# A change to a kernel

A Trainium2 kernel in raw Bass. Each change is traced through the code before it is run; then its result is given, and at the end why.

## The inputs

The reference program's inputs, by name, type and shape:

~~~text
x: float32 [16, 128, 256]
ctx_2048: float32 [16, 128, 256]
itok_BxS_0_1023: int32 [16, 128]
mask_BxS2_bk0: bool [16, 128]
L0_ffn_ln1_w: float32 [256]
L0_ffn_ln2_w: float32 [256]
L0_ffn_wq: float32 [256, 2048]
L0_ffn_wk: float32 [256, 2048]
L0_ffn_wv: float32 [256, 2048]
L0_ffn_wo: float32 [2048, 256]
L0_ffn_gate_w: float32 [16, 256]
L0_ffn_eg_w: float32 [16, 176, 256]
L0_ffn_eu_w: float32 [16, 176, 256]
L0_ffn_ed_w: float32 [16, 256, 176]
L0_ffn_sg_w: float32 [352, 256]
L0_ffn_su_w: float32 [352, 256]
L0_ffn_sd_w: float32 [256, 352]
L1_xattn_W_kvc: float32 [256, 64]
L1_xattn_W_dq: float32 [256, 96]
L1_xattn_W_uq: float32 [96, 2048]
L1_xattn_W_qr: float32 [96, 1024]
L1_xattn_W_uk: float32 [64, 2048]
L1_xattn_W_kr: float32 [64, 64]
L1_xattn_W_uv: float32 [64, 2048]
L1_xattn_W_o: float32 [2048, 256]
L1_ffn_gate_w: float32 [1024, 256]
L1_ffn_up_w: float32 [1024, 256]
L1_ffn_down_w: float32 [256, 1024]
~~~

## The kernel

This version passes the check below. Parts that the changes do not touch are left out, as marked.

~~~python
from contextlib import ExitStack
import concourse.bass as bass
from concourse import mybir
F32 = mybir.dt.float32
F32R = mybir.dt.float32r
I32 = mybir.dt.int32
U8 = mybir.dt.uint8
ALU = mybir.AluOpType
ACT = mybir.ActivationFunctionType
X_AXIS = mybir.AxisListType.X
ds = bass.ds
P = 128
BATCHES = 16
D = 256
# ... lines 15 to 17 left out
GW = GROUP * P
HEADS = 16
HD = 128
# ... lines 21 to 25 left out
def constants_and_state(nc, ctx, ins):
    e = Env()
    def sb(name, shape, dt=F32):
        return ctx.enter_context(nc.sbuf_tensor(name, shape, dt))
    e.X = sb("X", [P, BATCHES, D])
    e.stats = sb("stats", [P, BATCHES, 6])
# ... lines 32 to 37 left out
def rsqrt_steps(ve, link, var, y, t, u, last=None):
    link(ve.tensor_scalar(y.bitcast(I32), var.bitcast(I32), -0.5, 1597463007.0, ALU.mult, ALU.add))
    for n in range(3):
        link(ve.scalar_tensor_tensor(out=t, in0=y, scalar=-0.5, in1=y, op0=ALU.mult, op1=ALU.mult))
# ... lines 42 to 46 left out
def phase_a(nc, e, ins, w, mw, fw):
    HALF_TILES = BATCHES // 2
    with ExitStack() as ctx:
        def sb(name, shape, dt=F32):
            return ctx.enter_context(nc.sbuf_tensor(f"a_{name}", shape, dt))
        def sem(name):
            return ctx.enter_context(nc.semaphore(f"a_{name}"))
# ... lines 54 to 59 left out
        st, mv = sb("st", [P, BATCHES, 6]), sb("mv", [P, BATCHES, 2])
        va, rs, rr, nt, nu, nmax, sums, rec = (
            sb(n, [P, BATCHES]) for n in ("va", "rs", "rr", "nt", "nu", "nmax", "sums", "rec"))
        xn = sb("xn", [P, 2, GROUP, D])
# ... lines 64 to 66 left out
        bank = [ctx.enter_context(nc.psum_tensor(f"a_bank{i}", [P, GW], F32)) for i in range(8)]
        xT_ps, sc_ps, pT_ps, av_ps = bank[0:2], bank[2:4], bank[6:8], bank[4:6]
# ... lines 69 to 72 left out
        chain, valid_done, ln_ready, ln_out, x_turned, lnT_out = (
            sem(n) for n in ("chain", "valid_done", "ln_ready", "ln_out", "x_turned", "lnT_out"))
# ... lines 75 to 216 left out
                def link(instruction):
                    links[0] += 1
                    instruction.then_inc(chain, 1)
                    ve.wait_ge(chain, links[0])
# ... lines 221 to 290 left out
def phase_attention(nc, e, ins, w, mw, fw):
# ... lines 292 to 295 left out
    with ExitStack() as ctx:
        def sb(name, shape, dt=F32):
            return ctx.enter_context(nc.sbuf_tensor(name, shape, dt))
        def sem(name):
            return ctx.enter_context(nc.semaphore(name))
# ... lines 301 to 310 left out
        sc_ps = [ctx.enter_context(nc.psum_tensor(f"b_sc{i}", [P, GW], F32)) for i in range(2)]
# ... lines 312 to 423 left out
        def act_pass(act, it, last=False):
            for j in range(STEPS):
                S = it * STEPS + j
                for h in range(2):
                    act.wait_ge(max_done, 2 * S + h + 1)
                    for b in range(GROUP):
                        act.activation(prob[:, h, b], prob[:, h, b], ACT.Exp,
                                       bias=nmax[:, j % 2, h, b:b + 1],
# ... lines 432 to 460 left out
        def dve_pass(ve, it, first=False, last=False):
# ... lines 462 to 533 left out
        with nc.Block() as block:
            @block.sync
            def _(sp):
# ... lines 537 to 544 left out
            def _(pool):
# ... lines 546 to 550 left out
            def _(act):
# ... lines 552 to 557 left out
            def _(ve):
# ... lines 559 to 566 left out
            def _(pe):
# ... lines 568 to 573 left out
class Norm:
    def __init__(self, nc, ctx, tag, stats, banks):
        def sb(name, shape, dt=F32):
            return ctx.enter_context(nc.sbuf_tensor(f"{tag}_{name}", shape, dt))
        self.st, self.mv = stats, sb("mv", [P, BATCHES, 2])
        self.va, self.rs, self.shift = sb("va", [P, BATCHES]), sb("rs", [P, BATCHES]), sb("shift", [P, BATCHES])
        self.nt, self.nu = sb("nt", [P, BATCHES]), sb("nu", [P, BATCHES])
        self.xn = sb("xn", [P, 2, GROUP, D])
        self.banks = banks
        self.depth = len(banks) // KT
        self.chain, self.stats_done, self.ready, self.turned, self.hi_done, self.lo_done = (
            ctx.enter_context(nc.semaphore(f"{tag}_{n}")) for n in ("chain", "stats_done", "ready", "turned", "hi", "lo"))
    def bank(self, g, k):
# ... lines 587 to 591 left out
def norm_statistics(ve, n, src, eps, centred):
    links = [0]
    def link(instruction):
        links[0] += 1
        instruction.then_inc(n.chain, 1)
        ve.wait_ge(n.chain, links[0])
    for half in range(2):
        tiles = range(half * BATCHES // 2, (half + 1) * BATCHES // 2)
        c = slice(half * BATCHES // 2, (half + 1) * BATCHES // 2)
        va, rs, nt, nu, shift = (a[:, c] for a in (n.va, n.rs, n.nt, n.nu, n.shift))
# ... lines 602 to 617 left out
def norm_low(ve, n, g, hi, lo, weight=None):
# ... lines 619 to 633 left out
def norm_scalar(act, n, g, src, centred):
# ... lines 635 to 637 left out
    for b in range(GROUP):
        t = g * GROUP + b
        if centred:
            last = act.activation(n.xn[:, g % 2, b], src[:, t], ACT.Identity, scale=n.rs[:, t:t + 1],
                                  bias=n.shift[:, t:t + 1])
# ... lines 643 to 645 left out
def norm_high(act, n, g, hi, weight=None):
    act.wait_ge(n.turned, g + 1)
    for k in range(KT):
        scale = 1.0 if weight is None else weight[:, k:k + 1]
# ... lines 650 to 652 left out
def parts(pe, out, l_hi, l_lo, r_hi, r_lo, start, stop=False):
    pe.matmul(out, l_hi, r_hi, start=start, stop=False, skip_group_check=True)
    pe.matmul(out, l_hi, r_lo, start=False, stop=False, skip_group_check=True)
    return pe.matmul(out, l_lo, r_hi, start=False, stop=stop, skip_group_check=True)
# ... lines 657 to 665 left out
class MoeWeights:
    def __init__(self, nc, ctx):
        def sb(name, shape, dt=F32):
            return ctx.enter_context(nc.sbuf_tensor(f"m_{name}", shape, dt))
        self.hi = sb("hi", [P, SLOTS, WCOLS], F32R)
        self.lo = sb("lo", [P, SLOTS, SEL], F32R)
def phase_moe(nc, e, ins, mw):
# ... lines 673 to 677 left out
    with ExitStack() as ctx:
        def sb(name, shape, dt=F32):
            return ctx.enter_context(nc.sbuf_tensor(name, shape, dt))
        def sem(name):
            return ctx.enter_context(nc.semaphore(name))
# ... lines 683 to 693 left out
        inner = sb("inner", [P, 2, GW])
        in_hi = sb("in_hi", [P, RING, GW], F32R)
        in_lo = sb("in_lo", [P, RING, GW], F32R)
        bank = [ctx.enter_context(nc.psum_tensor(f"m_bank{i}", [P, GW], F32)) for i in range(8)]
        g_ps, u_ps, c_ps, o_ps = bank[0:2], bank[2:4], bank[4:6], bank[6:8]
# ... lines 699 to 710 left out
        g_done, u_done, c_done, silu_done, gated_done, inner_done = (
            sem(n) for n in ("g_done", "u_done", "c_done", "silu_done", "gated_done", "inner_done"))
        in_hid, in_lod, down_done, added = (sem(n) for n in ("in_hid", "in_lod", "down_done", "added"))
        def spread(a):
            return a.unsqueeze(2).broadcast_to([P, BATCHES, EXPERTS])
        def gate_vector(ve):
            links = [0]
            def link(instruction):
                links[0] += 1
                instruction.then_inc(g_chain, 1)
                ve.wait_ge(g_chain, links[0])
# ... lines 722 to 828 left out
        def ve_add(ve, it, i):
            S, g = it * STEPS + i, i // SLOTS
            ve.wait_ge(down_done, S + 1)
            for n in range(2):
                x = e.X[:, g * GROUP + 2 * n:g * GROUP + 2 * n + 2].rearrange("p t d -> p (t d)")
                if not (isinstance(it, int) and it == 0):
                    ve.wait_ge(added, 2 * (it * GROUPS + g) + n)
                ve.tensor_tensor(x, o_ps[n][:], x, ALU.add).then_inc(added, 1)
        def ve_pass(ve, it, first=False, last=False):
# ... lines 838 to 883 left out
        with nc.Block() as block:
            @block.sync
            def _(sp):
# ... lines 887 to 896 left out
            def _(pool):
# ... lines 898 to 900 left out
                pool.tensor_tensor(gate_parts[:, :, 1], gate[:], gate_parts[:, :, 0].bitcast(F32),
                                   ALU.subtract).then_inc(gate_split, 1)
                pool.tensor_tensor(e.X[:].rearrange("p t d -> p (t d)"), e.X[:].rearrange("p t d -> p (t d)"),
                                   e.Y[:].rearrange("p t d -> p (t d)"), ALU.add).then_inc(x_plus, 1)
# ... lines 905 to 909 left out
            def _(act):
# ... lines 911 to 918 left out
                for g in range(GROUPS):
                    act.wait_ge(cwT_done, g + 1)
                    act.activation(cwT[:, g * GW:(g + 1) * GW], cwT_ps[g][0:CW_ROWS, :], ACT.Copy).then_inc(cwT_hid, 1)
# ... lines 922 to 926 left out
            def _(ve):
# ... lines 928 to 939 left out
            def _(pe):
# ... lines 941 to 958 left out
KVC, QC, ROPE = 64, 96, 64
# ... lines 960 to 962 left out
class LatentState:
    def __init__(self, nc, ctx):
        def sb(name, shape, dt=F32):
            return ctx.enter_context(nc.sbuf_tensor(f"l_{name}", shape, dt))
        self.key = sb("key", [P, 2, BATCHES * P])
        self.val = sb("val", [P, BATCHES, 3 * KVC])
        self.mask = sb("mask", [P, BATCHES, P], F32R)
        self.wa_hi = sb("wa_hi", [QC, HEADS, P], F32R)
        self.wa_lo = sb("wa_lo", [QC, HEADS, P], F32R)
        self.wb_hi = sb("wb_hi", [QC, PAIRS, P], F32R)
        self.wb_lo = sb("wb_lo", [QC, PAIRS, P], F32R)
        self.wv_hi = sb("wv_hi", [P, PAIRS, D], F32R)
        self.wv_lo = sb("wv_lo", [P, PAIRS, D], F32R)
        self.tab = sb("tab", [P, 6, P])
def phase_latent_prepare(nc, e, ins, z, qc_hi, qc_lo):
    with ExitStack() as ctx:
        def sb(name, shape, dt=F32):
            return ctx.enter_context(nc.sbuf_tensor(f"k_{name}", shape, dt))
        def sem(name):
            return ctx.enter_context(nc.semaphore(f"k_{name}"))
# ... lines 983 to 998 left out
        bank = [ctx.enter_context(nc.psum_tensor(f"k_bank{i}", [P, GW], F32)) for i in range(8)]
# ... lines 1000 to 1011 left out
        def absorbed_parts(t, half, odd):
            cols = slice(KVC, P) if odd else slice(0, KVC)
            src = absorbed_ps[half][0:QC, :].rearrange("q (h c) -> q h c", c=KVC)[:, odd::2]
# ... lines 1015 to 1065 left out
        def act_keys(act, g):
# ... lines 1067 to 1069 left out
            act.activation(kvT, kvT_ps[:], ACT.Copy).then_inc(kvT_sb, 1)
            act.activation(z.key[0:KVC, 0, columns(g)], kvT_ps[0:KVC, :], ACT.Copy).then_inc(key_out, 1)
            act.activation(z.key[KVC:P, 1, columns(g)], kvT_ps[KVC:P, :], ACT.Copy).then_inc(key_out, 1)
            act.wait_ge(kv_done, g + 1)
            act.wait_ge(val_zero, 1)
            act.activation(z.val[:, g * GROUP:(g + 1) * GROUP, KVC:2 * KVC],
                           kv_ps[:, 0:GROUP * KVC].rearrange("p (b c) -> p b c", b=GROUP), ACT.Copy).then_inc(val_out, 1)
# ... lines 1077 to 1080 left out
        def ve_keys(ve, g):
# ... lines 1082 to 1088 left out
            ve.tensor_tensor(rot, rot, rot2, ALU.add).then_inc(r3, 1)
# ... lines 1090 to 1092 left out
        def ve_mask(ve):
# ... lines 1094 to 1098 left out
            ve.scalar_tensor_tensor(out=dist, in0=keys, scalar=LOOKBACK / 2,
                                    in1=segf[:].unsqueeze(2).broadcast_to([P, BATCHES, P]),
                                    op0=ALU.add, op1=ALU.subtract).then_inc(mask_chain, 1)
            ve.wait_ge(mask_chain, 2)
            ve.tensor_single_scalar(dist.bitcast(I32), dist.bitcast(I32), 0x7FFFFFFF, ALU.bitwise_and).then_inc(mask_chain, 1)
            ve.wait_ge(mask_chain, 3)
            ve.tensor_scalar(z.mask[:], dist, LOOKBACK / 2, -1.0e30, ALU.is_gt, ALU.mult).then_inc(masked, 1)
        with nc.Block() as block:
            @block.sync
            def _(sp):
# ... lines 1109 to 1119 left out
            def _(pool):
                links = [0]
                def link(instruction):
                    links[0] += 1
                    instruction.then_inc(pool_chain, 1)
                    pool.wait_ge(pool_chain, links[0])
# ... lines 1126 to 1128 left out
                pool.tensor_tensor(wdq_lo[:], wdq[:], wdq_hi[:].bitcast(F32), ALU.subtract).then_inc(wdq_split, 1)
# ... lines 1130 to 1138 left out
            def _(pe):
# ... lines 1140 to 1148 left out
            def _(act):
# ... lines 1150 to 1152 left out
                for half in range(2):
                    for odd in range(2):
                        out, src = absorbed_parts(z.wa_hi, half, odd)
                        act.activation(out, src, ACT.Copy).then_inc(a_hi, 1)
# ... lines 1157 to 1159 left out
                for g in range(GROUPS):
                    act.wait_ge(qc_done, g + 1)
                    act.activation(qc_hi[:, columns(g)], qc_ps[g % 2][0:QC, :], ACT.Copy).then_inc(qc_hid, 1)
# ... lines 1163 to 1168 left out
                for i in range(4):
                    act.activation(output_parts(z.wv_hi, i), wv_ps[i][:], ACT.Copy).then_inc(wv_hi, 1)
            @block.vector
            def _(ve):
                norm_statistics(ve, nrm, e.X, LN_EPS, True)
                for half in range(2):
                    for odd in range(2):
                        ve.wait_ge(a_hi, 2 * half + 2)
                        out, src = absorbed_parts(z.wa_lo, half, odd)
                        high, _ = absorbed_parts(z.wa_hi, half, odd)
                        ve.tensor_tensor(out, src, high.bitcast(F32), ALU.subtract).then_inc(a_lo, 1)
                norm_low(ve, nrm, 0, hT_hi, hT_lo)
                ve_mask(ve)
                for g in range(GROUPS):
                    ve.wait_ge(qc_hid, g + 1)
                    ve.tensor_tensor(qc_lo[:, columns(g)], qc_ps[g % 2][0:QC, :], qc_hi[:, columns(g)].bitcast(F32),
                                     ALU.subtract).then_inc(qc_lod, 1)
# ... lines 1186 to 1188 left out
                for i in range(4):
                    ve.wait_ge(wv_hi, i + 1)
                    ve.tensor_tensor(output_parts(z.wv_lo, i), wv_ps[i][:], output_parts(z.wv_hi, i).bitcast(F32),
                                     ALU.subtract).then_inc(wv_lo, 1)
def phase_latent_attention(nc, e, z, qc_hi, qc_lo):
    AHEAD = 2
    with ExitStack() as ctx:
        def sb(name, shape, dt=F32):
            return ctx.enter_context(nc.sbuf_tensor(f"t_{name}", shape, dt))
        def sem(name):
            return ctx.enter_context(nc.semaphore(f"t_{name}"))
# ... lines 1200 to 1207 left out
        bank = [ctx.enter_context(nc.psum_tensor(f"t_bank{i}", [P, GW], F32)) for i in range(8)]
# ... lines 1209 to 1213 left out
        pT_done, pT_out, pv_done, c_hid, c_lod, wo_done, added, val_in = (
            sem(n) for n in ("pT_done", "pT_out", "pv_done", "c_hid", "c_lod", "wo_done", "added", "val_in"))
# ... lines 1216 to 1255 left out
        def pe_turn(pe, it, i, h):
            S = it * PAIRS + i
            pe.wait_ge((norm_even, norm_odd)[h], S + 1)
            if h == 1:
                pe.wait_ge(pT_out, 2 * S + 1)
            elif not known_before(it, i, 1):
                pe.wait_ge(pT_out, 2 * S)
            for b in range(GROUP):
                mm = pe.transpose(pT_ps[:, b * P:(b + 1) * P], prob[:, i % 2, h, b], e.ident[:])
            mm.then_inc(pT_done, 1)
# ... lines 1266 to 1281 left out
        def pe_out(pe, it, i):
            S = it * PAIRS + i
            pe.wait_ge(c_lod, S + 1)
            if i == 0 and not known_before(it, i, 1):
                pe.wait_ge(added, 2 * it)
# ... lines 1287 to 1315 left out
        def act_turn(act, it, i, h):
            act.wait_ge(pT_done, 2 * (it * PAIRS + i) + h + 1)
            act.activation(pT[:, h], pT_ps[:], ACT.Copy).then_inc(pT_out, 1)
        def act_values(act, it, i):
            act.wait_ge(pv_done, it * PAIRS + i + 1)
            act.activation(c_hi[:, i % 2], c_ps[:], ACT.Copy).then_inc(c_hid, 1)
# ... lines 1322 to 1347 left out
        def ve_rec(ve, it, i, h):
            S = it * PAIRS + i
            ve.wait_ge(exp_done, GROUP * (2 * S + h + 1))
            ve.reciprocal(rec[:, i % 2, h], sums[:, i % 2, h]).then_inc(rec_done, 1)
# ... lines 1352 to 1354 left out
        def ve_values(ve, it, i):
            ve.wait_ge(c_hid, it * PAIRS + i + 1)
            ve.tensor_tensor(c_lo[:, i % 2], c_ps[:], c_hi[:, i % 2].bitcast(F32), ALU.subtract).then_inc(c_lod, 1)
        def ve_group_values(ve, it, first):
            if not first:
                ve.wait_ge(pv_done, it * PAIRS)
            ve.tensor_copy(val[:].rearrange("p b c -> p (b c)"),
                           z.val[:, ds(it * GROUP, GROUP)].rearrange("p b c -> p (b c)")).then_inc(val_in, 1)
        def ve_add(ve, it):
            ve.wait_ge(wo_done, it * PAIRS + PAIRS)
            for n in range(2):
                x = e.X[:, ds(it * GROUP + 2 * n, 2)].rearrange("p t d -> p (t d)")
                ve.tensor_tensor(x, wo_ps[n][:], x, ALU.add).then_inc(added, 1)
        def ve_pass(ve, it, first=False, last=False):
            for i in range(PAIRS):
                S = it * PAIRS + i
                before, ahead = shifted(it, i, -1, first, last), shifted(it, i, AHEAD, first, last)
                for h in range(2):
                    ve.wait_ge(scores_done, 2 * S + h + 1)
                    ve.tensor_reduce(nmax[:, i % 2, h], by_batch(sc_ps[h][:]), X_AXIS, ALU.max, negate=True).then_inc(max_done, 1)
# ... lines 1375 to 1386 left out
                if i == 1 and not first:
                    ve_add(ve, it - 1)
                if i >= 2 and last:
                    if i == 2:
                        ve.wait_ge(added, 2 * (GROUPS - 1))
                    early_statistics(ve, e.stats, e.X, i - 2, PAIRS - 2)
        def pool_sum(pool, it, i, h):
# ... lines 1394 to 1403 left out
            pool.tensor_tensor(q[rows, i % 2, h], q[rows, i % 2, h], rot[rows, :], ALU.add).then_inc(q_sum, 1)
# ... lines 1405 to 1413 left out
        with nc.Block() as block:
            @block.gpsimd
            def _(pool):
# ... lines 1417 to 1424 left out
            def _(act):
# ... lines 1426 to 1433 left out
            def _(ve):
# ... lines 1435 to 1439 left out
                with ve.Fori(1, GROUPS - 1) as it:
                    ve_pass(ve, it)
                ve_pass(ve, GROUPS - 1, last=True)
                ve_values(ve, GROUPS - 1, PAIRS - 1)
                ve_add(ve, GROUPS - 1)
            @block.tensor
            def _(pe):
                for i in range(AHEAD):
                    pe_rot(pe, 0, i)
                    pe_query(pe, 0, i, 0)
                    pe_query(pe, 0, i, 1)
                pe_pass(pe, 0, first=True)
                with pe.Fori(1, GROUPS - 1) as it:
                    pe_pass(pe, it)
                pe_pass(pe, GROUPS - 1, last=True)
                for h in range(2):
                    pe_turn(pe, GROUPS - 1, PAIRS - 1, h)
                pe_values(pe, GROUPS - 1, PAIRS - 1, ahead=False)
                pe_out(pe, GROUPS - 1, PAIRS - 2)
                pe_out(pe, GROUPS - 1, PAIRS - 1)
FFN = 1024
BLOCK = 32
FP8_MAX = 448.0
FP8_EPS = 1e-30
# ... lines 1464 to 1469 stand in the diff
            return ctx.enter_context(nc.sbuf_tensor(f"{tag}_{name}", shape, dt))
        n = width // BLOCK
        self.n = n
        self.top, self.scale, self.inverse = sb("top", [P, n]), sb("scale", [P, n]), sb("inverse", [P, n])
        if room is None:
            room = sb("room", [P, 2 * width])
        self.quot, self.magic = room[:, 0:width], room[:, width:2 * width]
        self.scaled, self.quotients, self.rounded, self.whole, self.restored, self.chain = (
            ctx.enter_context(nc.semaphore(f"{tag}_{s}"))
            for s in ("scaled", "quotients", "rounded", "whole", "restored", "chain"))
    def blocks(self, a):
        return a.rearrange("p (n w) -> p n w", w=BLOCK)
    def spread(self, a):
        return a.unsqueeze(2).broadcast_to([P, self.n, BLOCK])
    LINKS = 4
    def link(self, ve, at, k, instruction):
        instruction.then_inc(self.chain, 1)
        ve.wait_ge(self.chain, at * self.LINKS + k)
    def scales(self, ve, at, src):
        self.link(ve, at, 1, ve.tensor_reduce(self.top[:], self.blocks(src), X_AXIS, ALU.max, apply_absolute_value=True))
        if not (isinstance(at, int) and at == 0):
            ve.wait_ge(self.restored, at)
        self.link(ve, at, 2, ve.tensor_scalar(self.scale[:], self.top[:], 1.0 / FP8_MAX, FP8_EPS, ALU.mult, ALU.max))
        ve.reciprocal(self.inverse[:], self.scale[:]).then_inc(self.scaled, 1)
    def quotient(self, pool, at, src):
        pool.wait_ge(self.scaled, at + 1)
        pool.tensor_tensor(self.blocks(self.quot[:]), self.blocks(src), self.spread(self.inverse[:]),
                           ALU.mult).then_inc(self.quotients, 1)
    def round(self, ve, at):
        ve.wait_ge(self.quotients, at + 1)
        self.link(ve, at, 3, ve.tensor_single_scalar(self.magic[:].bitcast(I32), self.quot[:].bitcast(I32), EXPONENT,
                                                     ALU.bitwise_and))
        self.link(ve, at, 4, ve.tensor_scalar(self.magic[:], self.magic[:], FP8_LEAST, TO_EIGHTHS, ALU.max, ALU.mult))
        ve.tensor_tensor(self.quot[:], self.quot[:], self.magic[:], ALU.add).then_inc(self.rounded, 1)
    def restore(self, pool, at, out):
        pool.wait_ge(self.rounded, at + 1)
        pool.tensor_tensor(self.quot[:], self.quot[:], self.magic[:], ALU.subtract).then_inc(self.whole, 1)
        pool.wait_ge(self.whole, at + 1)
        pool.tensor_tensor(self.blocks(out), self.blocks(self.quot[:]), self.spread(self.scale[:]),
                           ALU.mult).then_inc(self.restored, 1)
class RawFfnWeights:
    CHUNKS = 6
    WIDTH = 1024
    def __init__(self, nc, ctx):
        self.raw = ctx.enter_context(nc.sbuf_tensor("fw_raw", [P, self.CHUNKS, self.WIDTH], F32))
        self.w_in = ctx.enter_context(nc.semaphore("fw_in"))
class FfnWeights:
    def __init__(self, nc, ctx):
        def sb(name, shape):
            return ctx.enter_context(nc.sbuf_tensor(f"f_{name}", shape, F32R))
        self.gu_hi, self.gu_lo = sb("gu_hi", [P, 2, KT, FFN]), sb("gu_lo", [P, 2, KT, FFN])
        self.down_hi, self.down_lo = sb("down_hi", [P, FFN // P, D]), sb("down_lo", [P, FFN // P, D])
def phase_ffn_weights(nc, e, raw, w):
    CHUNKS = RawFfnWeights.CHUNKS
    with ExitStack() as ctx:
        bank = [ctx.enter_context(nc.psum_tensor(f"fw_bank{i}", [P, GW], F32)) for i in range(8)]
        turned, hi_done, lo_done = (ctx.enter_context(nc.semaphore(f"fw_{n}")) for n in ("turned", "hi_done", "lo_done"))
# ... lines 1527 to 1531 left out
        his, los = (w.gu_hi, w.down_hi), (w.gu_lo, w.down_lo)
        def halves(c):
            return [(m, bank[2 * (c % 4) + m]) for m in range(2)]
        def by_tile(a):
            return a[:].rearrange("p (a b) -> p a b", a=GROUP)
        with nc.Block() as block:
            @block.tensor
            def _(pe):
                for c in range(CHUNKS):
                    if c >= 4:
                        pe.wait_ge(lo_done, 2 * (c - 3))
                    for m, ps in halves(c):
                        for a in range(GROUP):
                            at = (a * KT + m) * P if c < 4 else (4 * m + a) * P
                            mm = pe.transpose(ps[:, a * P:(a + 1) * P], raw[:, c, at:at + P], e.ident[:])
                    mm.then_inc(turned, 1)
            @block.scalar
            def _(act):
                for c in range(CHUNKS):
                    act.wait_ge(turned, c + 1)
                    for m, ps in halves(c):
                        act.activation(target(his, c, m), by_tile(ps), ACT.Copy).then_inc(hi_done, 1)
            @block.vector
            def _(ve):
                for c in range(CHUNKS):
                    for m, ps in halves(c):
# ... lines 1558 to 1563 stand in the diff
        def sb(name, shape, dt=F32):
            return ctx.enter_context(nc.sbuf_tensor(f"o_{name}", shape, dt))
# ... lines 1566 to 1647 stand in the diff
                    i = half * GROUP + a
                    mm = pe.transpose(iT_ps[half][:, a * P:(a + 1) * P], inner[:, par, i * P:(i + 1) * P], e.ident[:])
# ... lines 1650 to 1656 stand in the diff
        def ve_turn(ve, t):
            for half in range(2):
                ve.wait_ge(i_hid, 2 * t + half + 1)
                ve.tensor_tensor(iT_lo[:, 4 * half:4 * half + 4].rearrange("p a c -> p (a c)"), iT_ps[half][:],
# ... lines 1661 to 1678 stand in the diff
                def tile(n, t=t):
                    return None if isinstance(t, int) and not 0 <= t + n < BATCHES else t + n
                yield par, tile
        def pe_pass(pe, it):
            for par, tile in each(it):
                pe_up(pe, tile(0), par)
                if tile(1) is not None:
                    pe_input(pe, tile(1), 1 - par)
                if tile(-2) is not None:
                    pe_down(pe, tile(-2))
                if tile(-1) is not None:
                    pe_turn(pe, tile(-1), 1 - par)
        def act_pass(act, it):
            for par, tile in each(it):
# ... lines 1693 to 1723 stand in the diff
            with engine.Fori(2, PASSES - 2) as it:
                one_pass(engine, it)
            one_pass(engine, PASSES - 2)
            one_pass(engine, PASSES - 1)
        with nc.Block() as block:
            @block.vector
            def _(ve):
                links = [0]
                def link(instruction):
# ... lines 1733 to 1738 stand in the diff
                for t in range(BATCHES):
                    last = ve.bn_aggr(mv[:, t], e.stats[:, t])
# ... lines 1741 to 1767 stand in the diff
                passes(pe, pe_pass)
                pe_down(pe, BATCHES - 2)
                pe_turn(pe, BATCHES - 1, 1)
                pe_down(pe, BATCHES - 1)
            @block.sync
            def _(sp):
                with sp.Fori(0, BATCHES) as t:
                    sp.wait_ge(added, t + 1)
                    sp.dma_start(out[ds(t, 1)].rearrange("a p d -> p (a d)"), tile_of(e.X, t)).then_inc(stored, 16)
                sp.wait_ge(stored, 16 * BATCHES)
def attention_state(nc, ctx):
    w = Env()
    def sb(name, shape, dt=F32):
        return ctx.enter_context(nc.sbuf_tensor(name, shape, dt))
    w.hT_hi = sb("hT_hi", [P, KT, BATCHES * P], F32R)
    w.hT_lo = sb("hT_lo", [P, KT, BATCHES * P], F32R)
    w.raw = sb("w_raw", [P, 2, 4, KT, D])
    w.hi = sb("w_hi", [P, 2, 4, KT, D], F32R)
    w.lo = sb("w_lo", [P, 2, 4, KT, D], F32R)
    w.causal = sb("causal", [P, P])
    w.ln1 = sb("ln1", [P, KT])
    return w
def clear_semaphores(nc):
    used = sorted(nc.released_uncleared_semaphores)
    with nc.Block() as block:
        @block.gpsimd
        def _(pool):
            pool.sem_clear(range(used[0], used[-1] + 1))
def build_program(nc, ins, out):
    with ExitStack() as ctx:
        e = constants_and_state(nc, ctx, ins)
        fw = RawFfnWeights(nc, ctx)
        with ExitStack() as c0:
            mw = MoeWeights(nc, c0)
            e.Y = c0.enter_context(nc.sbuf_tensor("Y", [P, BATCHES, D], F32))
# ... lines 1803 to 1807 left out
        with ExitStack() as c2:
            z = LatentState(nc, c2)
            qc_hi = c2.enter_context(nc.sbuf_tensor("qc_hi", [QC, BATCHES * P], F32R))
            qc_lo = c2.enter_context(nc.sbuf_tensor("qc_lo", [QC, BATCHES * P], F32R))
# ... lines 1812 to 1818 left out
def layouts(i):
# ... lines 1820 to 1822 left out
    fill = np.zeros((TILES * P - EXPERTS * EI - SI, D), np.float32)
    def rows(experts, shared):
        return np.concatenate([experts.reshape(EXPERTS * EI, D), shared, fill]).reshape(TILES, P, D)
# ... lines 1826 to 1832 left out
    wo = i["L0_ffn_wo"].reshape(PAIRS, 2, P, D).transpose(2, 0, 1, 3)
# ... lines 1834 to 1838 left out
    scale = np.float32(1.0) / np.sqrt(np.float32(HD + ROPE))
    key = np.tile(np.arange(P, dtype=np.float32), (P, 1))
    tab = np.stack([scale * np.concatenate([one, cos[KVC:]]), scale * np.concatenate([cos[:ROPE], one]), scale * sin,
# ... lines 1842 to 1886 left out
~~~

## The check

Each version is built for the chip and then run in the instruction-level simulator with its race detector on. The run must end, and the outputs must be finite and agree with the reference within bounds. A version can fail by a data race, a semaphore race, a deadlock, NaN or inf, wrong values, a read of memory that it has not written, or a refusal by the build. The simulator fills memory that was never written with NaN and refuses most reads of bytes that still belong to an earlier tile. The race detector takes semaphore waits and drains, with what follows from them, as order. Queue order serves between TensorE's matmuls and transposes, except in the row-tile case below; on another engine it does not order a compute instruction's write after an earlier compute instruction's read, whatever the distance. It also counts as data races, when nothing orders them, two engines on one PSUM bank and 32-partition quadrant, reads included; two matmuls from different row tiles of one tiling mode into one bank and quadrant; and two Pool instructions in which different Q7 cores both read or both write the same 16 partitions, the cores being counted from each operand's start partition. A wait on an engine's compute instruction covers its earlier compute instructions. Most reads of SBUF or PSUM bytes last written under another tensor's name are refused, padding included.

## Change 1, to the kernel above

~~~diff
--- before.py
+++ after.py
@@ -1464,6 +1464,8 @@
 FP8_LEAST = 2.0 ** -6
 TO_EIGHTHS = 1.5 * 2.0 ** 20
 EXPONENT = 0x7F800000
+MAGIC_LEAST = TO_EIGHTHS * FP8_LEAST
+STATS_LINKS = 14
 class Quantizer:
     def __init__(self, nc, ctx, tag, width, room=None):
         def sb(name, shape, dt=F32):
@@ -1558,6 +1560,55 @@
                         ve.wait_ge(hi_done, 2 * c + m + 1)
                         ve.tensor_tensor(target(los, c, m), by_tile(ps), target(his, c, m).bitcast(F32),
                                          ALU.subtract).then_inc(lo_done, 1)
+class TileQuantizer:
+    def __init__(self, nc, ctx, tag, width, over):
+        def sb(name, shape, dt=F32):
+            return ctx.enter_context(nc.sbuf_tensor(f"{tag}_{name}", shape, dt))
+        n = width // BLOCK
+        self.n = n
+        self.top, self.scale, self.inverse = sb("top", [P, n]), sb("scale", [P, n]), sb("inverse", [P, n])
+        self.quot, self.power = sb("quot", [P, width]), sb("power", [P, width])
+        self.over = over if over is not None else sb("over", [P, width])[:]
+        self.scaled, self.quotients, self.powers, self.magics, self.rounded, self.wholes, self.restored, self.chain = (
+            ctx.enter_context(nc.semaphore(f"{tag}_{s}"))
+            for s in ("scaled", "quotients", "powers", "magics", "rounded", "wholes", "restored", "chain"))
+    def blocks(self, a):
+        return a.rearrange("p (n w) -> p n w", w=BLOCK)
+    def spread(self, a):
+        return a.unsqueeze(2).broadcast_to([P, self.n, BLOCK])
+    def ve_scales(self, ve, t, src):
+        ve.tensor_reduce(self.top[:], self.blocks(src), X_AXIS, ALU.max, apply_absolute_value=True).then_inc(self.chain, 1)
+        ve.wait_ge(self.chain, 2 * t + 1)
+        if not (isinstance(t, int) and t == 0):
+            ve.wait_ge(self.restored, t)
+        ve.tensor_scalar(self.scale[:], self.top[:], 1.0 / FP8_MAX, FP8_EPS, ALU.mult, ALU.max).then_inc(self.chain, 1)
+        ve.wait_ge(self.chain, 2 * t + 2)
+        ve.reciprocal(self.inverse[:], self.scale[:]).then_inc(self.scaled, 1)
+    def pool_quotient(self, pool, t, src):
+        pool.wait_ge(self.scaled, t + 1)
+        pool.tensor_tensor(self.blocks(self.quot[:]), self.blocks(src), self.spread(self.inverse[:]),
+                           ALU.mult).then_inc(self.quotients, 1)
+    def ve_power(self, ve, t):
+        ve.wait_ge(self.quotients, t + 1)
+        ve.tensor_single_scalar(self.power[:].bitcast(I32), self.quot[:].bitcast(I32), EXPONENT,
+                                ALU.bitwise_and).then_inc(self.powers, 1)
+    def act_magic(self, act, t, least):
+        act.wait_ge(self.powers, t + 1)
+        if not (isinstance(t, int) and t == 0):
+            act.wait_ge(self.wholes, t)
+        act.activation(self.over, self.power[:], ACT.Relu, scale=TO_EIGHTHS, bias=least[:, 0:1]).then_inc(self.magics, 1)
+    def ve_round(self, ve, t):
+        ve.wait_ge(self.magics, t + 1)
+        ve.scalar_tensor_tensor(out=self.quot[:], in0=self.over, scalar=MAGIC_LEAST, in1=self.quot[:], op0=ALU.add,
+                                op1=ALU.add).then_inc(self.rounded, 1)
+    def ve_whole(self, ve, t):
+        ve.wait_ge(self.rounded, t + 1)
+        ve.scalar_tensor_tensor(out=self.quot[:], in0=self.quot[:], scalar=MAGIC_LEAST, in1=self.over, op0=ALU.subtract,
+                                op1=ALU.subtract).then_inc(self.wholes, 1)
+    def pool_restore(self, pool, t, out):
+        pool.wait_ge(self.wholes, t + 1)
+        pool.tensor_tensor(self.blocks(out), self.blocks(self.quot[:]), self.spread(self.scale[:]),
+                           ALU.mult).then_inc(self.restored, 1)
 def phase_ffn(nc, e, w, out):
     PASSES = BATCHES // 2
     with ExitStack() as ctx:
@@ -1566,82 +1617,94 @@
         def sem(name):
             return ctx.enter_context(nc.semaphore(f"o_{name}"))
         mv = sb("mv", [P, BATCHES, 2])
-        va, rs, nt, nu = (sb(n, [P, BATCHES]) for n in ("va", "rs", "nt", "nu"))
+        va, rs, nt, nu, shift = (sb(n, [P, BATCHES]) for n in ("va", "rs", "nt", "nu", "shift"))
+        least = sb("least", [P, 1])
         xn = sb("xn", [P, 2, D])
         xT_hi, xT_lo = sb("xT_hi", [P, 2, KT, P], F32R), sb("xT_lo", [P, 2, KT, P], F32R)
         act_out = sb("act_out", [P, FFN])
         inner = sb("inner", [P, 2, FFN])
         iT_hi, iT_lo = sb("iT_hi", [P, FFN // P, P], F32R), sb("iT_lo", [P, FFN // P, P], F32R)
-        bank = [ctx.enter_context(nc.psum_tensor(f"o_bank{i}", [P, GW], F32)) for i in range(8)]
-        g_ps, u_ps, xT_ps, iT_ps, o_ps = bank[0:2], bank[2:4], bank[4], bank[5:7], bank[7]
-        qx, qi = Quantizer(nc, ctx, "ox", D), Quantizer(nc, ctx, "oi", FFN)
-        stats_chain, ready, x_turned, x_hid, x_lod = (sem(n) for n in ("stats", "ready", "x_turned", "x_hid", "x_lod"))
+        o_sb = sb("o_sb", [P, 2, D])
+        bank = [ctx.enter_context(nc.psum_tensor(f"o_bank{i}", [P, GW], F32)) for i in range(6)]
+        over_ps = ctx.enter_context(nc.psum_tensor("o_over", [P, 2 * GW], F32))
+        g_ps, u_ps = (bank[0], bank[2]), (bank[1], bank[0])
+        xT_ps, o_ps, iT_ps = bank[3][:, 0:D], bank[3][:, D:2 * D], bank[4:6]
+        qx, qi = TileQuantizer(nc, ctx, "ox", D, None), TileQuantizer(nc, ctx, "oi", FFN, over_ps[:])
+        stats_chain, least_set, normed, x_turned, x_hid, x_lod = (
+            sem(n) for n in ("stats", "least_set", "normed", "x_turned", "x_hid", "x_lod"))
         up_done, silu_done, inner_done = sem("up_done"), sem("silu_done"), sem("inner_done")
-        i_turned, i_hid, i_lod, down_done, added, stored = (sem(n) for n in ("i_turned", "i_hid", "i_lod", "down_done", "added", "stored"))
+        i_turned, i_hid, i_lod, down_done, o_out, added, stored = (
+            sem(n) for n in ("i_turned", "i_hid", "i_lod", "down_done", "o_out", "added", "stored"))
         def tile_of(x, t):
             return x[:, ds(t, 1)].rearrange("p a d -> p (a d)")
-        def first_tile(t):
-            return isinstance(t, int) and t == 0
-        def ve_input_a(ve, t, par):
-            if not (isinstance(t, int) and t < 2):
-                ve.wait_ge(x_turned, t - 1)
-            ve.tensor_scalar(xn[:, par], tile_of(e.X, t), mv[:, ds(t, 1), 0], rs[:, ds(t, 1)], ALU.subtract, ALU.mult)\
-                .then_inc(ready, 1)
-            ve.wait_ge(ready, t + 1)
-            qx.scales(ve, t, xn[:, par])
-        def ve_input_b(ve, t, par):
-            qx.round(ve, t)
-        def ve_input_c(ve, t, par):
-            ve.wait_ge(x_hid, t + 1)
-            ve.tensor_tensor(xT_lo[:, par].rearrange("p k c -> p (k c)"), xT_ps[:, 0:D],
-                             xT_hi[:, par].rearrange("p k c -> p (k c)").bitcast(F32), ALU.subtract).then_inc(x_lod, 1)
-        def pool_input_a(pool, t, par):
-            qx.quotient(pool, t, xn[:, par])
-        def pool_input_b(pool, t, par):
-            qx.restore(pool, t, xn[:, par])
+        def known_below(t, n):
+            return isinstance(t, int) and t < n
+        def act_norm(act, t, par):
+            if not known_below(t, 2):
+                act.wait_ge(x_turned, t - 1)
+            act.activation(xn[:, par], tile_of(e.X, t), ACT.Identity, scale=rs[:, ds(t, 1)], bias=shift[:, ds(t, 1)])\
+                .then_inc(normed, 1)
+        def ve_scales_x(ve, t, par):
+            ve.wait_ge(normed, t + 1)
+            qx.ve_scales(ve, t, xn[:, par])
+        def pool_quotient_x(pool, t, par):
+            qx.pool_quotient(pool, t, xn[:, par])
+        def pool_restore_x(pool, t, par):
+            qx.pool_restore(pool, t, xn[:, par])
         def pe_input(pe, t, par):
             pe.wait_ge(qx.restored, t + 1)
-            if not first_tile(t):
+            if not known_below(t, 1):
                 pe.wait_ge(x_lod, t)
             for k in range(KT):
                 mm = pe.transpose(xT_ps[:, k * P:(k + 1) * P], xn[:, par, k * P:(k + 1) * P], e.ident[:])
             mm.then_inc(x_turned, 1)
         def act_input(act, t, par):
             act.wait_ge(x_turned, t + 1)
-            if not (isinstance(t, int) and t < 2):
+            if not known_below(t, 2):
                 act.wait_ge(up_done, 2 * t - 2)
-            act.activation(xT_hi[:, par].rearrange("p k c -> p (k c)"), xT_ps[:, 0:D], ACT.Copy).then_inc(x_hid, 1)
+            act.activation(xT_hi[:, par].rearrange("p k c -> p (k c)"), xT_ps, ACT.Copy).then_inc(x_hid, 1)
+        def ve_input(ve, t, par):
+            ve.wait_ge(x_hid, t + 1)
+            ve.tensor_tensor(xT_lo[:, par].rearrange("p k c -> p (k c)"), xT_ps,
+                             xT_hi[:, par].rearrange("p k c -> p (k c)").bitcast(F32), ALU.subtract).then_inc(x_lod, 1)
         def pe_up(pe, t, par):
             pe.wait_ge(x_lod, t + 1)
-            if not first_tile(t):
-                pe.wait_ge(silu_done, 2 * t)
-                pe.wait_ge(inner_done, 2 * t)
             for half in range(2):
                 cols = slice(half * GW, (half + 1) * GW)
                 for a, ps in ((0, g_ps[half]), (1, u_ps[half])):
+                    if a == 0 and half == 0 and not known_below(t, 1):
+                        pe.wait_ge(inner_done, 2 * t)
+                    if a == 1 and half == 1:
+                        pe.wait_ge(silu_done, 2 * t + 1)
                     for k in range(KT):
                         mm = parts(pe, ps[:], xT_hi[:, par, k], xT_lo[:, par, k], w.gu_hi[:, a, k, cols], w.gu_lo[:, a, k, cols],
                                    start=(k == 0), stop=(k == KT - 1))
+                    if a == 0 and half == 0 and not known_below(t, 1):
+                        pe.wait_ge(silu_done, 2 * t)
                 mm.then_inc(up_done, 1)
         def act_silu(act, t, par):
             for half in range(2):
                 act.wait_ge(up_done, 2 * t + half + 1)
-                if not first_tile(t):
+                if not known_below(t, 1):
                     act.wait_ge(inner_done, 2 * t - 1 + half)
                 act.activation(act_out[:, half * GW:(half + 1) * GW], g_ps[half][:], ACT.Silu).then_inc(silu_done, 1)
         def ve_inner(ve, t, par):
-            if not (isinstance(t, int) and t < 2):
+            if not known_below(t, 2):
                 ve.wait_ge(i_turned, t - 1)
             for half in range(2):
                 cols = slice(half * GW, (half + 1) * GW)
                 ve.wait_ge(silu_done, 2 * t + half + 1)
                 ve.tensor_tensor(inner[:, par, cols], u_ps[half][:], act_out[:, cols], ALU.mult).then_inc(inner_done, 1)
-        def ve_scales(ve, t, par):
+        def ve_scales_i(ve, t, par):
             ve.wait_ge(inner_done, 2 * t + 2)
-            qi.scales(ve, t, inner[:, par])
+            qi.ve_scales(ve, t, inner[:, par])
+        def pool_quotient_i(pool, t, par):
+            qi.pool_quotient(pool, t, inner[:, par])
+        def pool_restore_i(pool, t, par):
+            qi.pool_restore(pool, t, inner[:, par])
         def pe_turn(pe, t, par):
             pe.wait_ge(qi.restored, t + 1)
-            if not first_tile(t):
+            if not known_below(t, 1):
                 pe.wait_ge(i_lod, 2 * t)
             for half in range(2):
                 for a in range(GROUP):
@@ -1650,7 +1713,7 @@
             mm.then_inc(i_turned, 1)
         def act_turn(act, t):
             act.wait_ge(i_turned, t + 1)
-            if not first_tile(t):
+            if not known_below(t, 1):
                 act.wait_ge(down_done, t)
             for half in range(2):
                 act.activation(iT_hi[:, 4 * half:4 * half + 4].rearrange("p a c -> p (a c)"), iT_ps[half][:], ACT.Copy).then_inc(i_hid, 1)
@@ -1661,18 +1724,23 @@
                                  iT_hi[:, 4 * half:4 * half + 4].rearrange("p a c -> p (a c)").bitcast(F32),
                                  ALU.subtract).then_inc(i_lod, 1)
         def pe_down(pe, t):
-            if not first_tile(t):
-                pe.wait_ge(added, t)
+            if not known_below(t, 1):
+                pe.wait_ge(o_out, t)
             for i in range(FFN // P):
                 if i % GROUP == 0:
                     pe.wait_ge(i_lod, 2 * t + i // GROUP + 1)
-                mm = parts(pe, o_ps[:, 0:D], iT_hi[:, i], iT_lo[:, i], w.down_hi[:, i], w.down_lo[:, i],
+                mm = parts(pe, o_ps, iT_hi[:, i], iT_lo[:, i], w.down_hi[:, i], w.down_lo[:, i],
                            start=(i == 0), stop=(i == FFN // P - 1))
             mm.then_inc(down_done, 1)
-        def ve_add(ve, t):
-            ve.wait_ge(down_done, t + 1)
+        def act_result(act, t, par):
+            act.wait_ge(down_done, t + 1)
+            if not known_below(t, 2):
+                act.wait_ge(added, t - 1)
+            act.activation(o_sb[:, par], o_ps, ACT.Copy).then_inc(o_out, 1)
+        def pool_add(pool, t, par):
+            pool.wait_ge(o_out, t + 1)
             x = tile_of(e.X, t)
-            ve.tensor_tensor(x, o_ps[:, 0:D], x, ALU.add).then_inc(added, 1)
+            pool.tensor_tensor(x, x, o_sb[:, par], ALU.add).then_inc(added, 1)
         def each(it):
             for par in range(2):
                 t = 2 * it + par
@@ -1693,31 +1761,44 @@
                 act_silu(act, tile(0), par)
                 if tile(1) is not None:
                     act_input(act, tile(1), 1 - par)
+                if tile(2) is not None:
+                    qx.act_magic(act, tile(2), least)
+                if tile(3) is not None:
+                    act_norm(act, tile(3), 1 - par)
                 if tile(-1) is not None:
                     act_turn(act, tile(-1))
+                qi.act_magic(act, tile(0), least)
+                if tile(-2) is not None:
+                    act_result(act, tile(-2), par)
         def ve_pass(ve, it):
             for par, tile in each(it):
                 ve_inner(ve, tile(0), par)
+                ve_scales_i(ve, tile(0), par)
+                if tile(2) is not None:
+                    qx.ve_power(ve, tile(2))
                 if tile(1) is not None:
-                    ve_input_c(ve, tile(1), 1 - par)
-                ve_scales(ve, tile(0), par)
-                if tile(2) is not None:
-                    ve_input_b(ve, tile(2), par)
+                    ve_input(ve, tile(1), 1 - par)
                 if tile(-1) is not None:
                     ve_turn(ve, tile(-1))
-                qi.round(ve, tile(0))
+                qi.ve_power(ve, tile(0))
+                if tile(2) is not None:
+                    qx.ve_round(ve, tile(2))
+                    qx.ve_whole(ve, tile(2))
                 if tile(3) is not None:
-                    ve_input_a(ve, tile(3), 1 - par)
-                if tile(-2) is not None:
-                    ve_add(ve, tile(-2))
+                    ve_scales_x(ve, tile(3), 1 - par)
+                qi.ve_round(ve, tile(0))
+                qi.ve_whole(ve, tile(0))
         def pool_pass(pool, it):
             for par, tile in each(it):
-                qi.quotient(pool, tile(0), inner[:, par])
+                qi_tile = tile(0)
+                pool_quotient_i(pool, qi_tile, par)
                 if tile(2) is not None:
-                    pool_input_b(pool, tile(2), par)
-                qi.restore(pool, tile(0), inner[:, par])
+                    pool_restore_x(pool, tile(2), par)
                 if tile(3) is not None:
-                    pool_input_a(pool, tile(3), 1 - par)
+                    pool_quotient_x(pool, tile(3), 1 - par)
+                if tile(-2) is not None:
+                    pool_add(pool, tile(-2), par)
+                pool_restore_i(pool, qi_tile, par)
         def passes(engine, one_pass):
             one_pass(engine, 0)
             one_pass(engine, 1)
@@ -1733,6 +1814,7 @@
                     links[0] += 1
                     instruction.then_inc(stats_chain, 1)
                     ve.wait_ge(stats_chain, links[0])
+                ve.memset(least[:], -MAGIC_LEAST).then_inc(least_set, 1)
                 for t in range(EARLY, BATCHES):
                     last = ve.bn_stats(e.stats[:, t], e.X[:, t])
                 link(last)
@@ -1741,27 +1823,38 @@
                 link(last)
                 link(ve.tensor_scalar(va[:], mv[:, :, 1], LN_EPS, None, ALU.add))
                 rsqrt_steps(ve, link, va[:], rs[:], nt[:], nu[:])
+                link(ve.scalar_tensor_tensor(out=shift[:], in0=mv[:, :, 0], scalar=-1.0, in1=rs[:], op0=ALU.mult, op1=ALU.mult))
                 for t in range(2):
-                    ve_input_a(ve, t, t)
-                    ve_input_b(ve, t, t)
-                ve_input_c(ve, 0, 0)
-                ve_input_a(ve, 2, 0)
+                    ve_scales_x(ve, t, t)
+                    qx.ve_power(ve, t)
+                    qx.ve_round(ve, t)
+                    qx.ve_whole(ve, t)
+                ve_input(ve, 0, 0)
+                ve_scales_x(ve, 2, 0)
                 passes(ve, ve_pass)
                 ve_turn(ve, BATCHES - 1)
-                ve_add(ve, BATCHES - 2)
-                ve_add(ve, BATCHES - 1)
             @block.gpsimd
             def _(pool):
                 for t in range(2):
-                    pool_input_a(pool, t, t)
-                    pool_input_b(pool, t, t)
-                pool_input_a(pool, 2, 0)
+                    pool_quotient_x(pool, t, t)
+                    pool_restore_x(pool, t, t)
+                pool_quotient_x(pool, 2, 0)
                 passes(pool, pool_pass)
+                pool_add(pool, BATCHES - 2, 0)
+                pool_add(pool, BATCHES - 1, 1)
             @block.scalar
             def _(act):
+                act.wait_ge(least_set, 1)
+                act.wait_ge(stats_chain, STATS_LINKS)
+                for t in range(2):
+                    act_norm(act, t, t)
+                    qx.act_magic(act, t, least)
                 act_input(act, 0, 0)
+                act_norm(act, 2, 0)
                 passes(act, act_pass)
                 act_turn(act, BATCHES - 1)
+                act_result(act, BATCHES - 2, 0)
+                act_result(act, BATCHES - 1, 1)
             @block.tensor
             def _(pe):
                 pe_input(pe, 0, 0)
~~~

### Trace

1. Hunks in order.
   - Constants `MAGIC_LEAST` and `STATS_LINKS = 14` are added.
   - `TileQuantizer` replaces `Quantizer` in this phase: buffers top, scale, inverse, quot, power, over, and eight semaphores per instance. Steps are spread over VectorE, ACT and Pool.
   - `phase_ffn` allocations: new `shift`, `least`, `o_sb`. PSUM becomes six one-bank tensors plus `over_ps`. `g_ps, u_ps = (bank[0], bank[2]), (bank[1], bank[0])`; `xT_ps, o_ps` are the two halves of `bank[3]`; `iT_ps = bank[4:6]`; `oi` takes `over_ps` as `over`.
   - The normalisation moves to ACT (`normed`); the `pe_up` waits are rearranged.
   - `pe_down` waits on `o_out`; `act_result` copies to `o_sb`, and `pool_add` adds into `e.X`.
   - The pass bodies, prologues and epilogues are reordered for VectorE, ACT and Pool. `pe_pass` keeps its printed order.

2. PSUM space. `GW` is GROUP * 128; FFN 1024 is covered by two halves of GW, so GW is 512. A `[P, GW]` F32 tensor is 2 KiB, one bank. Six plus a two-bank `over_ps` make eight banks exactly, which fits.

3. Operands. `ve_round` and `ve_whole` for `oi` take one PSUM input (`self.over`) and one SBUF input (`quot`), and the Trainium skill's PSUM page allows VectorE one PSUM tensor input. ACT writes `over_ps` as fp32, a 4-byte dtype. Pool touches only `quot`, `scale`, `inverse`, `xn`, `inner`, `o_sb` and `e.X`, all SBUF. These operands are legal.

4. Arithmetic. Relu(power*TO_EIGHTHS - MAGIC_LEAST) plus MAGIC_LEAST is max(power*TO_EIGHTHS, MAGIC_LEAST). That equals the old magic max(power, FP8_LEAST)*TO_EIGHTHS. The largest power is 2^8, so the magic reaches 1.5*2^28, and the subtraction of 1.5*2^14 is exact in fp32. `ve_whole` subtracts the same two parts. Values hold.

5. Is 14 the right link count? Printed: one after `bn_stats`, one after `bn_aggr`, one for `va`, one for `shift`, one opening `rsqrt_steps`. The rest of that loop is partly left out; three links in each of three trips would give 14. The deciding lines are not printed, so this rests open, though the number is consistent.

6. Bank 0 now carries gate half 0 and up half 1. At tile t, `pe_up` waits `inner_done >= 2t` before rewriting bank 0, so VectorE's read of up half 1 of tile t-1 is over. Before up half 1 it waits `silu_done >= 2t+1`, ACT's read of gate half 0. That silu needs only `up_done 2t+1`, incremented after half 0, so there is no cycle. Bank 2 is rewritten after the wait `silu_done 2t`, and bank 1 is covered by `inner_done 2t`. Sound.

7. `over_ps`: ACT writes for tile t after `wholes >= t`; VectorE reads after `magics >= t+1`. Each hand-over is waited on. `quot`: Pool's next quotient follows its own restore and a `scaled` wait that comes after `restored >= t` on VectorE. Closed.

8. Do the queues cycle? At iteration t the chain is: silu, `ve_inner`, `ve_scales_i`, Pool `quot_i`. VectorE's `qx.ve_power(t+2)` needs Pool's quotient from iteration t-1. ACT's `act_magic(t+2)` follows, and `ve_turn(t-1)` needs `act_turn`, which needs `pe_turn(t-1)` and an earlier restore. `qi.ve_power(t)` releases `qi.act_magic(t)`; `qx.ve_whole(t+2)` releases Pool's restore; that releases `ve_scales_x(t+3)`, and `act_result(t-2)` releases `pool_add`. Every wait names something earlier in this order, so no deadlock shows.

9. Bank 3 is the new sharing: `xT_ps, o_ps, iT_ps = bank[3][:, 0:D], bank[3][:, D:2 * D], bank[4:6]`. Before, these were bank[4] and bank[7]. Columns differ, but collisions go by bank and quadrant, and both halves cover all 128 partitions. Are PE writes to `o_ps` kept apart from ACT and VectorE reads of `xT_ps`?
   - `pe_pass` at tile t runs `pe_up(t)`, `pe_input(t+1)`, `pe_down(t-2)`, `pe_turn(t-1)`.
   - `pe_input(t+1)` increments `x_turned` to t+2, which frees `act_input(t+1)` to read `xT_ps`. That gives `x_hid`, and `ve_input(t+1)` reads `xT_ps` and raises `x_lod` to t+2.
   - `pe_down(t-2)` follows directly, waiting only on `o_out >= t-2` and on `i_lod` up to 2(t-2)+2.

10. Real numbers at t = 2. `pe_input(3)` raises `x_turned` to 4. `pe_down(0)` is tile 0, so `known_below(0, 1)` skips the `o_out` wait; it waits `i_lod >= 1`, then 2. Those come from `ve_turn(0)`, in VectorE iteration 1 (`tile(-1)` with tile(0) = 1). In that iteration VectorE has run `ve_input(2)`, not `ve_input(3)`. `ve_turn(0)` followed ACT's `act_turn(0)` in ACT iteration 1, before `act_input(3)` in iteration 2. So `pe_down(0)` may write bank 3 columns 256 to 511 while ACT, and then VectorE, read columns 0 to 255. `x_lod >= 4` is next waited on by `pe_up(3)`, after `pe_down(0)`.

11. Could an indirect wait order them? A middle trip, t = 8: `pe_down(6)` needs `o_out >= 6`, which is `act_result(5)` at the end of ACT iteration 7, before `act_input(9)` in iteration 8. `i_lod` 13 and 14 are from VectorE iteration 7, ahead of `ve_input(9)`. Neither wait reaches the reads of tile 9. In the other direction the readers wait on `x_turned`, posted before `pe_down`. The pair is unordered at t = 14 as well, the last trip that has `pe_input(t+1)`. The PSUM page says a different address in the same bank and quadrant still collides and the hardware does not arbitrate.

12. The reverse pairing: `act_result(t-2)` reads `o_ps`; the next PE write to bank 3 is `pe_input(t+2)`, after `pe_up(t+1)` waited `silu_done >= 2t+3`. That silu comes after `act_result(t-2)` on ACT, so it is covered. `ve_input(t+1)` against `act_result(t-2)` on reads: `qi.act_magic(t)` waits on `qi.ve_power(t)`, later than `ve_input(t+1)`. Both are ordered, leaving the fault one-sided.

13. Weighing. The arithmetic, operands and progress hold; the link count is open. The fault in steps 9 to 11 is unordered on every schedule from t = 2 onward. Forecast: the race detector should report a PSUM bank conflict on `bank[3]`, between TensorE's `pe_down` writes and the `act_input` or `ve_input` reads.

Verdict before the run: it fails with a data race (chance of passing: 4 in 100).

### Result

The version failed with a data race.

~~~text
PsumBankConflict: PSUM bank conflict (core 0): Activation READ(o_bank3) and the earlier PE WRITE(o_bank3) both use PSUM bank 3, partitions 0-31, and nothing orders them: the earlier instruction is PE instruction #7612 and engine Activation is only synchronized with PE instructions through #7592.
Prior Instruction I-13284 :  PE Matmult out=[dt.float32@o_bank3_set+256:[[512, 128], [1, 256]]] in=[dt.float32r@f_down_lo_set+1536:[[2048, 128], [1, 256]], dt.float32r@o_iT_hi_set+768:[[1024, 128], [1, 128]]] start_tensor_calc=False stop_tensor_calc=False tile_size=(128, 128) tile_position=(0, 0) 
Current Instruction I-12909 : ACT Activation wait:S[o_up_done]>=4 out=[dt.float32r@o_xT_hi_set+256:[[512, 128], [1, 256]]] in=[dt.float32@o_bank3_set:[[512, 128], [1, 256]], 0, 1, 0] func=ActivationFunctionType.Copy  update:S[o_x_hid]++1
~~~

## Trying a fix

Steps 9 to 11 found it. The PE write (`f_down_lo_set+1536`, `o_iT_hi_set+768`) is `pe_down(0)`, i = 6; the Activation read, waiting `o_up_done>=4`, is `act_input(3)`. PE needs `x_lod >= 4` before `pe_down(0)`, generally `tile(1) + 1`, covering both readers.

~~~diff
--- before.py
+++ after.py
@@ -1754,4 +1754,6 @@
                     pe_input(pe, tile(1), 1 - par)
                 if tile(-2) is not None:
+                    if tile(1) is not None:
+                        pe.wait_ge(x_lod, tile(1) + 1)
                     pe_down(pe, tile(-2))
                 if tile(-1) is not None:
~~~

`ve_input(t+1)` follows `x_hid`, so the wait puts both reads of `xT_ps` before `pe_down(t-2)`. It needs only work ahead of `act_turn(t-1)` and `ve_turn(t-1)`, and `pe_turn(t-2)` is already issued, so no cycle appears. The guard omits the wait at tile 15, where `pe_up` has already waited `x_lod >= 16`. Bank 3's other hand-overs look ordered. The remaining risk is a later fault that this early stop hid. Chance of passing: 88 in 100.

The patched version passed the check.

The pass bears out the reading of steps 9 to 11: with `x_lod` waited on before `pe_down`, the conflict is gone and no second fault shows; the patched version was not run on a chip. The patch cures the fault and keeps the packed bank. It gives up the overlap of `pe_down(t-2)` with the two reads of `xT_ps` for tile t+1. Tile 15 and the epilogue needed no mending.

## Why change 1 failed

The rule comes from the Trainium skill's PSUM page: two engines may not touch one bank and 32-partition quadrant at once, even at different columns. Before the change `xT_ps` was bank[4] and `o_ps` was bank[7], so `pe_down` could run beside the reads of `xT_ps` with no wait between them.

A run on a chip can go wrong: the page measured `PSUM_COLLISION` with wrong read data when such accesses overlap.

The trace in hindsight. The forecast was right, and steps 9 to 11 decided it. One detail of step 6 is false, without effect on its conclusion: the silu of gate half 0 does not need only `up_done`, since from t = 1 `act_silu` also waits `inner_done` >= 2t - 1, a count that `pe_up(t)` has already waited past. Step 9 names only `x_turned` for the ACT reader; its `up_done` wait is also met earlier on PE, by `pe_up(1)`, so it adds no order. Step 5 rested on left-out lines of `rsqrt_steps`; the patched version passed with the constant unchanged, which supports 14. Of the two pairs that step 13 names, the report shows the `act_input` one; the `x_lod` wait orders the `ve_input` one too.

To carry over. When PSUM tensors are packed into one bank, list every engine's accesses per bank and quadrant, reads included, and check that waits, direct or through other engines, put every two accesses by different engines in order, whichever comes first. Here `pe_down` had to wait for the reads of `xT_ps`.
